# A change to a kernel

A Trainium2 kernel in raw Bass. Each change is traced through the code before it is run; then its result is given, and at the end why.

## The inputs

From the reference program:

~~~python
kernel_name = 'mk_adaln_ffn_d2_seqx_r2_a3fd0e'
~~~

The reference program's inputs, by name, type and shape:

~~~text
x: float32 [32, 128, 2048]
itok_B_3_7: int32 [32]
itok_B_0_7: int32 [32]
itok_B_2182_4065: int32 [32]
_lenS: int32 [32]
L0_cond_A: float32 [8, 2048, 16]
L0_cond_B: float32 [8, 16, 2048]
L0_ffn_up: float32 [16, 128, 512]
L0_ffn_down: float32 [16, 512, 128]
L0_ffn_perm: int32 [2048]
L1_cond_W_sess: float32 [8, 128, 256]
L1_cond_b_sess: float32 [8, 256]
L1_cond_W2: float32 [256, 128]
L1_cond_b2: float32 [128]
L1_ffn_qweight: int32 [2048, 1536]
L1_ffn_weight_scale: float32 [2048, 1]
L1_ffn_weight_zero_point: float32 [2048, 1]
L1_ffn_bias: float32 [2048]
~~~

## The kernel

This version passes the check below. Parts that the changes do not touch are left out, as marked.

~~~python
from contextlib import ExitStack
import numpy as np
import concourse.bass as bass
from concourse import mybir
# ... lines 5 to 10 stand in the diff
P = 128
B, C, D = 32, 128, 2048
NA, R = 8, 16
H, M = 16, 512
NS, HID = 8, 256
NK = D // P
GB = 4
GT = GB * C
NG = B // GB
HQ = 4
NQ = H // HQ
MT = M // P
KG = 7 * R
NIT = NQ * NG
# ... lines 25 to 30 stand in the diff
    if isinstance(i, int) and not 0 <= i2 < LAST:
        return None
# ... lines 33 to 44 stand in the diff
def build(nc, xT, adown, bdown, up, down, w_sess, b_sess, w2, b2, qw, dense, perm, perm_row,
          adapter, session, chan_len, time_len, ident, expand, rows, out):
    with ExitStack() as top:
        def sem(name):
            return top.enter_context(nc.semaphore(name))
        def sb(ctx, name, shape, dt):
            return ctx.enter_context(nc.sbuf_tensor(name, shape, dt))
# ... lines 52 to 58 stand in the diff
        rows_sb = sb(top, "rows_sb", [P, 2], F32)
        perm_sb = sb(top, "perm_sb", [P, NK], I32)
        shift = sb(top, "shift", [P, NK], I32)
        ysum = sb(top, "ysum", [P, STEPS], F32)
        dense_sb = sb(top, "dense_sb", [P, 3, NK], F32)
        nzero = sb(top, "nzero", [P, NK], F32)
        st01 = ExitStack()
        x_idx = sb(st01, "x_idx", [P, NIT, HQ], I32)
# ... lines 67 to 73 stand in the diff
        w2l = sb(st01, "w2l", [P, 2, P], F32R)
        dwt = sb(st01, "dwt", [P, HQ, 2, MT, P], F32R)
        gw = sb(st01, "gw", [P, HQ, NA, M], BF16)
        bxw = sb(st01, "bxw", [P, 2, GT], BF16)
        xt = sb(st01, "xt", [P, 2, HQ, GT], F32)
        psum = top.enter_context(nc.psum_tensor("psum", [P, 8, 512], F32))
        s_small = sem("small_loaded")
        s_tab = sem("tables_ready")
        s_up = sem("up_loaded")
# ... lines 83 to 95 stand in the diff
        s_bsp = sem("bx_split")
        s_bst = sem("bx_stored")
# ... lines 98 to 105 stand in the diff
        s_ph1 = sem("stage0_done")
        st0 = ExitStack()
        up_sb = sb(st0, "up_sb", [P, 2, M], F32)
# ... lines 109 to 130 stand in the diff
        cl_i = sb(st0, "cl_i", [P, B], I32)
        tl_i = sb(st0, "tl_i", [P, B], I32)
        pr_i = sb(st0, "pr_i", [P, D], I32)
        bs_sb = sb(st0, "bs_sb", [P, 2, NS], F32)
        seq = sb(st0, "seq", [P, NS, B], F32)
        pmod = sb(st0, "pmod", [P, NK], I32)
        st0.close()
        st1 = ExitStack()
        xch_ = sb(st1, "x1c_h", [P, 2, GB, HQ * P], F32R)
# ... lines 140 to 152 stand in the diff
        DN, TX, YP, TY = (psum[:, b, :] for b in range(4, 8))
# ... lines 154 to 163 stand in the diff
        s_gs = sem("gelu_split")
        s_dn = sem("down_product")
        s_x1 = sem("x1_ready")
        s_tx = sem("x1_turned")
# ... lines 168 to 170 left out
        s_gl1 = sem("mixer_gelu")
        s_gh1 = sem("mixer_high")
        s_gs1 = sem("mixer_split")
        s_m2 = sem("y_product")
        s_yb = sem("y_bias_added")
# ... lines 176 to 182 stand in the diff
        yr = sb(st2, "yr", [P, 4, GT], F32)
        yh = sb(st2, "yh", [P, 4, GT], F32R)
        yl = sb(st2, "yl", [P, 4, GT], F32R)
        ones = sb(st2, "ones", [P, P], F32)
# ... lines 187 to 213 left out
        def wait_y_used(eng, g, half, k):
            hh = 2 * g + half
            if k >= 4:
                wait(eng, s_yu, hh * (NK - 1) + k - 3)
            elif not (isinstance(hh, int) and hh == 0):
                if k < 3:
                    eng.wait_ge(s_yu, (hh - 1) * (NK - 1) + k + NK - 3)
# ... lines 221 to 225 left out
        def _(sp):
            for dst, src in ((perm_sb, perm), (ad_i, adapter), (se_i, session), (cl_i, chan_len),
                             (tl_i, time_len), (rows_sb, rows), (ident_sb, ident),
                             (expand_sb, expand), (pr_i, perm_row), (b2_sb, b2)):
                sp.dma_start(dst[:], src[:]).then_inc(s_small, 16)
            sp.dma_start(bs_sb[:].rearrange("p a b -> p (a b)"), b_sess[:]).then_inc(s_small, 16)
            sp.dma_start(dense_sb[:].rearrange("p a b -> p (a b)"), dense[:]).then_inc(s_small, 16)
            sp.dma_start(w2raw[:].rearrange("p a b -> p (a b)"), w2[:]).then_inc(s_small, 16)
# ... lines 234 to 258 stand in the diff
            for q in range(NQ):
                for hq in range(HQ):
                    h = q * HQ + hq
# ... lines 262 to 287 stand in the diff
            def load_half(g, half):
                for k in range(NK):
                    n = k % 4
                    it = g + NG * (k // HQ)
                    it = it if isinstance(it, int) else sp.snap(it)
                    wait(sp, s_ysp, (2 * g + half) * NK + k - 3)
                    sp.dma_start(yr[:, n, :],
                                 y_dram[bass.ds(it, 1), :, k % HQ, :].rearrange("o p t -> (o p) t")).then_inc(s_yld[n], 16)
                    if 6 <= k < 14 and not (isinstance(g, int) and g == 0 and half == 0):
                        load_x1(g, half, k - 6)
            def load_x1(g, half, n):
                row = g * D + (half - 1) * 8 * P + n * P
                row = row if isinstance(row, int) else sp.snap(row)
                if n == 0 and isinstance(g, int):
                    sp.wait_ge(s_qf, NK)
                wait(sp, s_o, (2 * g + half - 1) * 8 + n - 3)
                sp.dma_start(x1r[:, n % 4, :], x1_dram[bass.ds(row, P), :]).then_inc(s_x1l[n % 4], 16)
# ... lines 305 to 311 left out
            for n in range(8):
                sp.wait_ge(s_os[n], 16 * NG * 2)
        @block.gpsimd
        def _(pool):
            pool.wait_ge(s_small, SMALL)
            for k in range(NK):
                nc.gpsimd.indirect_dma_start(
                    arow[:, k, :], None, adown[:],
                    bass.IndirectOffsetOnAxis(ap=perm_sb[:, k:k + 1], axis=0)).then_inc(s_apg, 16)
            pool.wait_ge(s_apg, 16 * NK)
            pool.wait_ge(s_tab, 1)
            def gather_x(it, par, n):
                nc.gpsimd.tensor_copy(sx_idx[:, par, :], x_idx[:, bass.ds(it, 1), :].rearrange("p o h -> p (o h)")).then_inc(s_idx, 1)
                pool.wait_ge(s_idx, n)
                pool.sem_inc(s_seen, 1)
                for hq in range(HQ):
                    nc.gpsimd.indirect_dma_start(
                        xt[:, par, hq, :], None, xT[:],
                        bass.IndirectOffsetOnAxis(ap=sx_idx[:, par, hq:hq + 1], axis=0)).then_inc(s_xld[par], 16)
            def gather_w(it, par, n):
                nc.gpsimd.tensor_copy(sw_idx[:, par, :], w_idx[:, bass.ds(it, 1), :].rearrange("p o h -> p (o h)")).then_inc(s_idx, 1)
                pool.wait_ge(s_idx, n)
                pool.sem_inc(s_seen, 1)
                for b in range(GB):
# ... lines 336 to 372 stand in the diff
            pool.wait_ge(s_ph2, 4)
            for k in range(NK):
                wait(pool, s_qf, k - 1)
                nc.gpsimd.indirect_dma_start(
                    qraw[:, k % 2, :], None, qw[:],
                    bass.IndirectOffsetOnAxis(ap=perm_sb[:, k:k + 1], axis=0)).then_inc(s_q[k % 2], 16)
            with pool.Fori(0, 2 * NG) as hh:
                for n in range(8):
                    row = pool.snap(hh * 8 * P + n * P)
                    pool.wait_ge(s_o, hh * 8 + n + 1)
                    pool.sem_inc(s_seen, 1)
                    pool.dma_start(out[bass.ds(row, P), :], dt_[:, n, :]).then_inc(s_os[n], 16)
# ... lines 385 to 416 stand in the diff
            chosen = [None] * GB
            def hidden(i, k, part):
                u = U[(k + part) % 2]
                for m in range(2):
                    for b in range(GB):
                        col = (2 * part + m) * P
                        g_tile = gw[0:KG, k % HQ, bass.ds(chosen[b], 1), col:col + P].rearrange("p o m -> p (o m)")
# ... lines 424 to 430 stand in the diff
                if now:
                    if k % HQ == 0:
                        for b in range(GB):
                            col = (2 * i + k // HQ) * GB + b
# ... lines 435 to 438 left out
                    wait(pe, s_gl, 2 * s)
                    hidden(i, k, 0)
                if tx:
                    j = UNROLL * tx[0] + tx[1]
                    pe.wait_ge(s_x1, j + 1)
                    wait(pe, s_xl, j)
                    for b in range(GB):
                        mm = nc.tensor.transpose(TX[:, b * C:(b + 1) * C],
                                                 xt[:, tx[1] // HQ, tx[1] % HQ, b * C:(b + 1) * C], ident_sb[:])
                    mm.then_inc(s_tx, 1)
                if now:
# ... lines 450 to 460 stand in the diff
                    for m in range(MT):
                        for w, a in ((0, ah), (1, ah), (0, al)):
                            mm = nc.tensor.matmul(DN, dwt[:, hq, w, m, :], a[:, dn[1] % 2, m // 2, m % 2, :],
                                                  start=(n == 0), stop=(n == 3 * MT - 1))
                            n += 1
                    mm.then_inc(s_dn, 1)
                if ty:
# ... lines 468 to 476 stand in the diff
                    if b == 0:
                        pe.wait_ge(s_wld[par], 16 * GB * (m1[0] + 1))
                        pe.wait_ge(s_xl, v + GB)
                    if now:
                        pe.wait_ge(s_gl, 2 * s + 1)
                    else:
                        pe.wait_ge(s_gl, 2 * STEPS)
                        pe.wait_ge(s_gl1, v - 1)
                    u = U[k % 2]
                    for x in range(2):
                        n = 0
                        for w, a in ((0, xch_), (1, xch_), (0, xcl_)):
                            mm = nc.tensor.matmul(u[:, x, :], ws[:, par, b, w, x * P:(x + 1) * P],
                                                  a[:, par, b, :], start=(n == 0), stop=(n == 2))
                            n += 1
                    mm.then_inc(s_m1, 1)
                if m2:
# ... lines 494 to 503 stand in the diff
            pe.sem_inc(s_m2, CREDIT)
            step_loop(pe, step, 8)
            pe.sem_inc(s_ph2, 1)
            pe.wait_ge(s_ph2, 4)
            for b in range(B):
                pe.wait_ge(s_sd, b + 2)
                bank = b // GB
                mm = nc.tensor.matmul(psum[:, bank, b % GB * C:(b % GB + 1) * C], ones[:], sdiag[:, b % 2, :],
                                      start=True, stop=True)
                mm.then_inc(s_sm, 1)
            def dense_group(g):
                for half in range(2):
                    for k in range(NK):
                        pe.wait_ge(s_qf, k + 1)
                        pe.wait_ge(s_ysp, g * 2 * NK + half * NK + k + 1)
                        for n in range(8):
                            if k == 0:
                                if half == 0 and isinstance(g, int):
                                    pe.wait_ge(s_se, n + 1)
                                else:
                                    pe.wait_ge(s_t, g * NK + half * 8 + n - 7)
# ... lines 525 to 527 left out
                            mm = nc.tensor.matmul(psum[:, n, :], q_sb[:, k, col:col + P], yl[:, k % 4, :],
                                                  start=False, stop=(k == NK - 1))
                            if k == NK - 1:
                                mm.then_inc(s_acc, 1)
                            elif n == 7:
                                mm.then_inc(s_yu, 1)
# ... lines 534 to 537 left out
        def _(act):
            act.wait_ge(s_wsp, 1)
            act.dma_start(ws_dram[0:NS * C, :].rearrange("(s c) h -> c s h", c=C),
                          wsp[:].rearrange("p s x h -> p s (x h)").bitcast(F32)).then_inc(s_wst, 16)
            act.dma_start(ws_dram[NS * C:NS * C + 1, :], zrow[:]).then_inc(s_wst, 16)
            def prepare(g):
# ... lines 544 to 573 stand in the diff
                s = UNROLL * i + k
                wait(act, s_dn, s - 1)
# ... lines 576 to 582 stand in the diff
                if now:
                    act.wait_ge(s_u, 2 * s + 1)
                    gelu(i, k, 0)
                if tx:
                    j = UNROLL * tx[0] + tx[1]
                    act.wait_ge(s_tx, j + 1)
                    if tx[1] % HQ == 0:
                        wait(act, s_m1, j - HQ)
                    dst = xch_[:, tx[1] // HQ, :, tx[1] % HQ * P:(tx[1] % HQ + 1) * P]
                    nc.scalar.activation(dst, TX.rearrange("p (b t) -> p b t", b=GB), ACT.Copy).then_inc(s_xh, 1)
                if now:
                    act.wait_ge(s_u, 2 * s + 2)
                    gelu(i, k, 1)
# ... lines 596 to 603 stand in the diff
                    wait(act, s_gs1, v)
                    b = UNROLL * (m1[0] % (NG // 2)) + m1[1]
                    for x in range(2):
                        a = nc.scalar.activation(raw[:, 2, x, :], U[k % 2][:, x, :], ACT.Gelu,
                                                 bias=bias_v[:, x, bass.ds(b, 1)])
                    a.then_inc(s_gl1, 1)
# ... lines 610 to 627 stand in the diff
                act.wait_ge(s_sm, GB * (bank + 1))
                nc.scalar.activation(sum_sb[:, bank, :], psum[:, bank, :], ACT.Copy).then_inc(s_se, 1)
            def unpack(k):
                act.wait_ge(s_qb, k + 1)
                nc.scalar.activation(q_sb[:, k, :], qraw[:, k % 2, :], ACT.Copy).then_inc(s_qf, 1)
            def y_high(g, half, k):
                act.wait_ge(s_yld[k % 4], 16 * (8 * g + 4 * half + k // 4 + 1))
                wait_y_used(act, g, half, k)
                nc.scalar.activation(yh[:, k % 4, :], yr[:, k % 4, :], ACT.Copy).then_inc(s_yh, 1)
# ... lines 637 to 659 left out
        def _(dve):
# ... lines 661 to 690 left out
            v.tensor_tensor(wsp[:, :, 1, :], wraw[:], wsp[:, :, 0, :].bitcast(F32), ALU.subtract).then_inc(s_wsp, 1)
# ... lines 692 to 702 left out
            dve.wait_ge(s_tab, 1)
            dve.wait_ge(s_apg, 16 * NK)
            base = done
# ... lines 706 to 755 stand in the diff
                    wait(dve, s_ty, v3)
                    b = UNROLL * (ym_item[0] % (NG // 2)) + ym_item[1]
# ... lines 758 to 763 stand in the diff
                    low(k % 2, 0, s_gs)
                if tx:
                    j = UNROLL * tx[0] + tx[1]
                    dve.wait_ge(s_xh, j + 1)
                    cols = slice(tx[1] % HQ * P, (tx[1] % HQ + 1) * P)
                    par = tx[1] // HQ
                    v.tensor_tensor(xcl_[:, par, :, cols], TX.rearrange("p (b t) -> p b t", b=GB),
                                    xch_[:, par, :, cols].bitcast(F32), ALU.subtract).then_inc(s_xl, 1)
# ... lines 772 to 783 stand in the diff
            dve.sem_inc(s_ph2, 1)
            dve.wait_ge(s_ph2, 4)
            v.memset(ones[:], 1.0).then_inc(s_sd, 1)
            n_tot = 0
            ys = ysum[:].rearrange("p (q b) -> p q b", b=B)
            for a, b in ((ys[:, 0, :], ys[:, 1, :]), (ytot[:], ys[:, 2, :]), (ytot[:], ys[:, 3, :])):
                v.tensor_tensor(ytot[:], a, b, ALU.add).then_inc(s_tot, 1)
                n_tot += 1
                dve.wait_ge(s_tot, n_tot)
            for b in range(B):
                wait(dve, s_sm, b - 1)
                v.tensor_scalar(sdiag[:, b % 2, :], ident_sb[:], ytot[:, b:b + 1], None, ALU.mult).then_inc(s_sd, 1)
# ... lines 796 to 799 left out
            def y_low(g, half, k):
                dve.wait_ge(s_yh, (2 * g + half) * NK + k + 1)
                v.tensor_tensor(yl[:, k % 4, :], yr[:, k % 4, :], yh[:, k % 4, :].bitcast(F32),
                                ALU.subtract).then_inc(s_ysp, 1)
            def zero_point(g, half):
                last_g = g - 1 if half == 0 else g
                for n in range(8):
                    nn = 8 * (1 - half) + n
                    dve.wait_ge(s_acc, (2 * g + half - 1) * 8 + n + 1)
                    wait(dve, s_os[n], 16 * (2 * g + half - 1))
                    v.scalar_tensor_tensor(dt_[:, n, :], sum_sb[:, bass.ds(last_g, 1), :].rearrange("p o t -> p (o t)"),
                                           nzero[:, nn:nn + 1], psum[:, n, :], ALU.mult, ALU.add).then_inc(s_t, 1)
# ... lines 812 to 880 left out
~~~

## The check

Each version is built for the chip and then run in the instruction-level simulator with its race detector on. The run must end, and the outputs must be finite and agree with the reference within bounds. A version can fail by a data race, a semaphore race, a deadlock, NaN or inf, wrong values, a read of memory that it has not written, or a refusal by the build. The simulator fills memory that was never written with NaN and refuses most reads of bytes that still belong to an earlier tile. The race detector takes semaphore waits and drains, with what follows from them, as order. Queue order serves between TensorE's matmuls and transposes, except in the row-tile case below; on another engine it does not order a compute instruction's write after an earlier compute instruction's read, whatever the distance. It also counts as data races, when nothing orders them, two engines on one PSUM bank and 32-partition quadrant, reads included; two matmuls from different row tiles of one tiling mode into one bank and quadrant; and two Pool instructions in which different Q7 cores both read or both write the same 16 partitions, the cores being counted from each operand's start partition. A wait on an engine's compute instruction covers its earlier compute instructions. Most reads of SBUF or PSUM bytes last written under another tensor's name are refused, padding included.

## Change 1, to the kernel above

~~~diff
--- before.py
+++ after.py
@@ -5,6 +5,7 @@
 F32 = mybir.dt.float32
 F32R = mybir.dt.float32r
 BF16 = mybir.dt.bfloat16
+F16 = mybir.dt.float16
 I32 = mybir.dt.int32
 ALU = mybir.AluOpType
 ACT = mybir.ActivationFunctionType
@@ -25,6 +26,8 @@
 STEPS = NIT * HQ
 UNROLL = 8
 LAST = STEPS // UNROLL
+AHEAD = 2
+KC = NK // HQ
 CREDIT = 1
 def earlier(i, k, lag):
     i2, k2 = i + (k - lag) // UNROLL, (k - lag) % UNROLL
@@ -33,12 +36,15 @@
     return i2, k2
 def step_loop(engine, body, tail):
     for k in range(UNROLL):
-        body(0, k)
-    with engine.Fori(1, LAST) as i:
+        body(0, k, k // HQ + AHEAD)
+    with engine.Fori(1, (NG - AHEAD) // 2) as i:
         for k in range(UNROLL):
-            body(i, k)
+            body(i, k, 2 * i + (k // HQ + AHEAD))
+    with engine.Fori((NG - AHEAD) // 2, LAST) as i:
+        for k in range(UNROLL):
+            body(i, k, None)
     for k in range(tail):
-        body(LAST, k)
+        body(LAST, k, None)
 def wait(engine, sem, count):
     if not (isinstance(count, int) and count <= 0):
         engine.wait_ge(sem, count)
@@ -52,7 +58,6 @@
         g_dram = nc.dram_tensor("g_parts", [H, 3, R, NA, M], BF16).ap()
         bx_dram = nc.dram_tensor("bx_parts", [NG, P, GT], BF16).ap()
         ws_dram = nc.dram_tensor("ws_parts", [NS * C + 1, 2 * HID], F32).ap()
-        dw_dram = nc.dram_tensor("down_parts", [H, P, 2 * MT * P], F32).ap()
         y_dram = nc.dram_tensor("y_rows", [NIT, P, HQ, GT], F32).ap()
         x1_dram = nc.dram_tensor("x1_rows", [NG * D, GT], F32).ap()
         ident_sb = sb(top, "ident_sb", [P, P], F32)
@@ -67,7 +72,7 @@
         w_idx = sb(st01, "w_idx", [P, NIT, GB], I32)
         ad_v = sb(st01, "ad_v", [P, NIT, GB], I32)
         time_f = sb(st01, "time_f", [P, B], F32)
-        permrow_f = sb(st01, "permrow_f", [P, D], F32)
+        permrow_f = sb(st01, "permrow_f", [P, D], F16)
         bias_v = sb(st01, "bias_v", [P, 2, B], F32)
         b2_sb = sb(st01, "b2_sb", [P, 1], F32)
         w2h = sb(st01, "w2h", [P, 2, P], F32R)
@@ -83,13 +88,15 @@
         s_bld = sem("b_loaded")
         s_apg = sem("a_rows_loaded")
         s_acol = sem("a_tiles_picked")
-        s_xc = [sem(f"x_chunk_loaded{c}") for c in range(4)]
+        s_xc = [sem(f"x_chunk_loaded{c}") for c in range(2)]
         s_xcu = sem("x_chunk_used")
         s_draw = sem("down_loaded")
+        s_dpart = sem("down_part_made")
         s_gmm = sem("g_product")
         s_ghi = sem("g_high")
         s_gsp = sem("g_split")
         s_gst = sem("g_stored")
+        s_bxa = sem("bx_chunk_added")
         s_bxe = sem("bx_copied")
         s_sel = sem("select_ready")
         s_bxs = sem("bx_selected")
@@ -98,8 +105,6 @@
         s_wsp = sem("w_split")
         s_wst = sem("w_stored")
         s_dhi = sem("down_high")
-        s_dsp = sem("down_split")
-        s_dst = sem("down_stored")
         s_dv = sem("vector_step")
         s_bmid = sem("bx_middle")
         s_tot = sem("y_totals")
@@ -109,22 +114,13 @@
         arow = sb(st0, "arow", [P, NK, P], F32)
         acol = sb(st0, "acol", [P, 2, P], F32)
         zrow = sb(st0, "zrow", [1, 2 * HID], F32)
-        bcol = sb(st0, "bcol", [P, NK, P], F32)
-        xch = sb(st0, "xch", [P, 4, 4, GT], F32)
         gpart = sb(st0, "gpart", [P, 3, 2, M], BF16)
         grest = sb(st0, "grest", [P, 2, M], F32)
-        bx_sb = sb(st0, "bx_sb", [P, GT], F32)
-        bxp = sb(st0, "bxp", [P, 3, GT], BF16)
-        bxrest = sb(st0, "bxrest", [P, GT], F32)
-        sel = sb(st0, "sel", [P, GB, P], F32)
-        expand_sb = sb(st0, "expand_sb", [P, P], F32)
-        amask = sb(st0, "amask", [P, B], F32)
         cmask = sb(st0, "cmask", [P, B], F32)
         w_row = sb(st0, "w_row", [P, 2, B], F32)
         wraw = sb(st0, "wraw", [P, NS, HID], F32)
         wsp = sb(st0, "wsp", [P, NS, 2, HID], F32R)
-        draw = sb(st0, "draw", [P, 2, MT * P], F32)
-        dsp = sb(st0, "dsp", [P, 2, 2, MT * P], F32R)
+        draw0 = sb(st0, "draw0", [P, HQ, MT * P], F32)
         w2raw = sb(st0, "w2raw", [P, 2, P], F32)
         ad_i = sb(st0, "ad_i", [P, B], I32)
         se_i = sb(st0, "se_i", [P, B], I32)
@@ -140,13 +136,27 @@
         xcl_ = sb(st1, "x1c_l", [P, 2, GB, HQ * P], F32R)
         ws = sb(st1, "ws", [P, 2, GB, 2, HID], F32R)
         raw = sb(st1, "act_raw", [P, 3, 2, 512], F32)
-        ah = sb(st1, "act_h", [P, 2, 3, 2, 512], F32R)
-        al = sb(st1, "act_l", [P, 2, 3, 2, 512], F32R)
+        ah = sb(st1, "act_h", [P, 2, 2, 2, 512], F32R)
+        al = sb(st1, "act_l", [P, 2, 2, 2, 512], F32R)
+        mh = sb(st1, "mixer_h", [P, 2, 512], F32R)
+        ml = sb(st1, "mixer_l", [P, 2, 512], F32R)
         yb = sb(st1, "y_biased", [P, 512], F32)
         ym = sb(st1, "y_masked", [P, 512], F32)
-        yt = sb(st1, "y_turned", [P, 2, HQ, P], F32)
+        yt = sb(st1, "y_turned", [P, HQ, P], F32)
         sx_idx = sb(st1, "step_x_idx", [P, 2, HQ], I32)
         sw_idx = sb(st1, "step_w_idx", [P, 2, GB], I32)
+        stb = ExitStack()
+        bcol = sb(stb, "bcol", [P, NK, P], F32)
+        xch = sb(stb, "xch", [P, 2, KC // 2, GT], F32)
+        bx_sb = sb(stb, "bx_sb", [P, GT], F32)
+        bxp = sb(stb, "bxp", [P, 3, GT], BF16)
+        sel = sb(stb, "sel", [P, GB, P], F32)
+        expand_sb = sb(stb, "expand_sb", [P, P], F32)
+        amask = sb(stb, "amask", [P, B], F32)
+        stb.close()
+        stc = ExitStack()
+        draw = sb(stc, "draw", [P, HQ, MT * P], F32)
+        stc.close()
         st1.close()
         st01.close()
         U = [psum[:, 0:2, :], psum[:, 2:4, :]]
@@ -154,10 +164,11 @@
         s_gld = [sem(f"g_loaded{n}") for n in range(HQ)]
         s_bld1 = [sem(f"bx_loaded{n}") for n in range(2)]
         s_wld = [sem(f"w_loaded{n}") for n in range(2)]
-        s_dld = [sem(f"down_parts_loaded{n}") for n in range(HQ)]
+        s_dld = sem("down_parts_ready")
         s_xld = [sem(f"x_rows_loaded{n}") for n in range(2)]
         s_x1st = [sem(f"x1_rows_stored{n}") for n in range(2)]
         s_seen = sem("pool_waited")
+        s_sp_seen = sem("sync_waited")
         s_idx = sem("step_idx_ready")
         s_u = sem("hidden_product")
         s_gl = sem("gelu_done")
@@ -176,7 +187,7 @@
         s_ym = sem("y_mask_applied")
         s_ty = sem("y_turned_product")
         s_ye = sem("y_turned_copied")
-        s_yst = [sem(f"y_stored{n}") for n in range(2)]
+        s_yst = sem("y_stored")
         st2 = ExitStack()
         q_sb = sb(st2, "q_sb", [P, NK, D], F32R)
         sum_sb = sb(st2, "sum_sb", [P, NG, GT], F32)
@@ -234,25 +245,35 @@
             sp.dma_start(wraw[:], w_sess[:].rearrange("(s c) h -> c s h", c=C)).then_inc(s_small, 16)
             sp.dma_start(bcol[:], bdown.rearrange("(k p) r -> p k r", p=P)).then_inc(s_bld, 16)
             def load_chunk(g, c):
-                src = xT[bass.ds(g * D + c * 4 * P, 4 * P), :].rearrange("(k p) t -> p k t", p=P)
-                sp.dma_start(xch[:, c, :, :], src).then_inc(s_xc[c], 16)
-            def load_weights(g):
+                for h in range(2):
+                    row = g * D + (c * KC + h * (KC // 2)) * P
+                    row = row if isinstance(row, int) else sp.snap(row)
+                    wait(sp, s_xcu, 2 * (HQ * g + c) + h - 1)
+                    sp.dma_start(xch[:, h, :, :],
+                                 xT[bass.ds(row, KC // 2 * P), :].rearrange("(k p) t -> p k t", p=P)).then_inc(s_xc[h], 16)
+            def load_up(g):
+                g = g if isinstance(g, int) else sp.snap(g)
+                wait(sp, s_gmm, g)
                 sp.dma_start(up_sb[:].rearrange("p h m -> p (h m)"),
                              up[:, bass.ds(g * 2 * M, 2 * M)]).then_inc(s_up, 16)
-                sp.dma_start(draw[:].rearrange("p a m -> p (a m)"),
-                             down[:, bass.ds(g * 2 * MT * P, 2 * MT * P)]).then_inc(s_draw, 16)
-            load_weights(0)
-            for c in range(4):
+            def load_down(q, dst):
+                sp.dma_start(dst[:].rearrange("p a m -> p (a m)"),
+                             down[:, q * HQ * MT * P:(q + 1) * HQ * MT * P]).then_inc(s_draw, 16)
+            load_up(0)
+            load_chunk(0, 0)
+            load_down(0, draw0)
+            for c in range(1, HQ):
                 load_chunk(0, c)
-            with sp.Fori(1, NG) as g:
-                sp.wait_ge(s_gmm, g)
-                sp.wait_ge(s_dsp, g)
-                load_weights(g)
-                for c in range(4):
-                    sp.wait_ge(s_xcu, 4 * g - 3 + c)
-                    load_chunk(g, c)
-            def load_bx(g, par, free):
+            load_up(1)
+            for c in range(HQ):
+                load_chunk(1, c)
+            with sp.Fori(2, H // 2) as g:
+                load_up(g)
+            def load_bx(g, par, free, stored):
                 g = g if isinstance(g, int) else sp.snap(g)
+                if not (isinstance(stored, int) and stored == 0):
+                    wait(sp, s_bst, stored)
+                    sp.sem_inc(s_sp_seen, 1)
                 wait(sp, s_u, free)
                 sp.dma_start(bxw[:, par, :],
                              bx_dram[bass.ds(g, 1), :, :].rearrange("o p m -> (o p) m")).then_inc(s_bld1[par], 16)
@@ -262,26 +283,31 @@
                     wait(sp, s_u, 2 * (STEPS // NQ * q - HQ + 1 + hq) if q else 0)
                     if h % 2 == 0:
                         sp.wait_ge(s_gst, 48 * (h // 2 + 1))
-                        sp.wait_ge(s_dst, 16 * (h // 2 + 1))
                     for rep in range(4):
                         parts, lo, n = ((0, 2), 2 * R * rep, 2 * R) if rep < 3 else ((2, 3), 6 * R, R)
                         sp.dma_start(gw[lo:lo + n, hq, :, :].rearrange("p a m -> p (a m)"),
                                      g_dram[h, parts[0]:parts[1], :, :, :].rearrange("x r a m -> (x r) (a m)")).then_inc(s_gld[hq], 16)
-                    wait(sp, s_dn, (STEPS // NQ * q - HQ + 1 + hq) if q else 0)
-                    sp.dma_start(dwt[:, hq, :, :, :].rearrange("p x m d -> p (x m d)").bitcast(F32),
-                                 dw_dram[h, :, :]).then_inc(s_dld[hq], 16)
                 def iteration(j, par):
                     it = NG * q + 2 * j + par
                     if not (isinstance(j, int) and it == NIT - 1):
-                        load_bx((2 * j + par + 1) % NG, 1 - par, 2 * HQ * it)
+                        last = isinstance(j, int) and j == NG // 2 - 1 and par == 1
+                        load_bx((2 * j + par + 1) % NG, 1 - par, 2 * HQ * it, 0 if q or last else 64 * (it + 2))
+                    if q == 0 and not (isinstance(j, int) and j == NG // 2 - 1):
+                        for c in range(HQ):
+                            load_chunk(it + AHEAD, c)
                 if q == 0:
-                    sp.wait_ge(s_bst, 64 * NG)
-                    load_bx(0, 0, 0)
+                    load_bx(0, 0, 0, 64)
                 iteration(0, 0)
                 iteration(0, 1)
                 with sp.Fori(1, NG // 2 - 1) as j:
                     iteration(j, 0)
                     iteration(j, 1)
+                if q + 1 < NQ:
+                    if q == 0:
+                        sp.wait_ge(s_bst, 64 * NG)
+                    else:
+                        sp.wait_ge(s_dld, HQ * (q + 1))
+                    load_down(q + 1, draw)
                 iteration(NG // 2 - 1, 0)
                 iteration(NG // 2 - 1, 1)
             sp.wait_ge(s_ph2, 4)
@@ -336,37 +362,56 @@
                     nc.gpsimd.indirect_dma_start(
                         ws[:, par, b, :, :].rearrange("p x h -> p (x h)").bitcast(F32), None, ws_dram[:],
                         bass.IndirectOffsetOnAxis(ap=sw_idx[:, par, b:b + 1], axis=0)).then_inc(s_wld[par], 16)
-            def scatter_x1(it, par):
-                for hq in range(HQ):
-                    pool.wait_ge(s_x1, HQ * it + hq + 1)
-                    pool.sem_inc(s_seen, 1)
-                    nc.gpsimd.indirect_dma_start(
-                        x1_dram[:], bass.IndirectOffsetOnAxis(ap=sx_idx[:, par, hq:hq + 1], axis=0),
-                        xt[:, par, hq, :], None).then_inc(s_x1st[par], 16)
+            def scatter_x1(it, par, hq):
+                pool.wait_ge(s_x1, HQ * it + hq + 1)
+                pool.sem_inc(s_seen, 1)
+                nc.gpsimd.indirect_dma_start(
+                    x1_dram[:], bass.IndirectOffsetOnAxis(ap=sx_idx[:, par, hq:hq + 1], axis=0),
+                    xt[:, par, hq, :], None).then_inc(s_x1st[par], 16)
             pool.sem_inc(s_ph1, 1)
             gather_x(0, 0, 1)
             gather_x(1, 1, 2)
             enter_stage1(pool)
             pool.wait_ge(s_wst, 32)
             gather_w(0, 0, 3)
-            def iteration(it, par, first):
-                scatter_x1(it, par)
+            def down_parts(q, hq):
+                pool.wait_ge(s_draw, 16 * (q + 1))
+                nc.gpsimd.tensor_copy(dwt[:, hq, 0, :, :].rearrange("p m d -> p (m d)"), draw[:, hq, :]).then_inc(s_dpart, 1)
+                pool.wait_ge(s_dpart, (q - 1) * HQ + hq + 1)
+                nc.gpsimd.tensor_tensor(dwt[:, hq, 1, :, :].rearrange("p m d -> p (m d)"), draw[:, hq, :],
+                                        dwt[:, hq, 0, :, :].rearrange("p m d -> p (m d)").bitcast(F32),
+                                        ALU.subtract).then_inc(s_dld, 1)
+            def iteration(it, par, quad):
+                for hq in range(HQ):
+                    scatter_x1(it, par, hq)
+                    if quad is not None and quad + 1 < NQ:
+                        down_parts(quad + 1, hq)
                 if not (isinstance(it, int) and it >= NIT - 2):
                     pool.wait_ge(s_tx, HQ * (it + 1))
-                    pool.wait_ge(s_x1st[par], 16 * HQ * (first + 1))
+                    pool.wait_ge(s_x1st[par], 16 * HQ * ((it - par) // 2 + 1))
                     pool.sem_inc(s_seen, 1)
                     gather_x(it + 2, par, 2 * it + 4)
                 if not (isinstance(it, int) and it == NIT - 1):
                     wait(pool, s_m1, HQ * it)
                     pool.sem_inc(s_seen, 1)
                     gather_w(it + 1, 1 - par, 2 * it + 5 if not (isinstance(it, int) and it >= NIT - 2) else 2 * NIT)
-            iteration(0, 0, 0)
-            iteration(1, 1, 0)
-            with pool.Fori(1, NIT // 2 - 1) as j:
-                iteration(2 * j, 0, j)
-                iteration(2 * j + 1, 1, j)
-            iteration(NIT - 2, 0, 0)
-            iteration(NIT - 1, 1, 0)
+            def store_bx(g):
+                pool.wait_ge(s_bsp, g + 1)
+                pool.sem_inc(s_seen, 1)
+                for lo, part in ((0, 0), (32, 1), (64, 2), (96, 0)):
+                    pool.dma_start(bx_dram[bass.ds(g, 1), lo:lo + 32, :].rearrange("o p t -> (o p) t"),
+                                   bxp[lo:lo + 32, part, :]).then_inc(s_bst, 16)
+            for q in range(NQ):
+                def pair(j):
+                    for par in range(2):
+                        it = NG * q + 2 * j + par
+                        iteration(it, par, q if isinstance(j, int) and j == NG // 2 - 1 and par == 1 else None)
+                        if q == 0 and not (isinstance(j, int) and j == NG // 2 - 1):
+                            store_bx(it + AHEAD)
+                pair(0)
+                with pool.Fori(1, NG // 2 - 1) as j:
+                    pair(j)
+                pair(NG // 2 - 1)
             for par in range(2):
                 pool.wait_ge(s_x1st[par], 16 * HQ * NIT // 2)
             pool.sem_inc(s_ph2, 1)
@@ -385,32 +430,40 @@
         @block.tensor
         def _(pe):
             pe.wait_ge(s_bld, 16)
-            def adapter_rows(g):
+            def weights(g):
                 pe.wait_ge(s_up, 16 * g + 16)
                 pe.wait_ge(s_acol, g + 1)
                 wait(pe, s_gsp, g)
                 for n in range(2):
                     mm = nc.tensor.matmul(psum[:, n, :], acol[:, n, :], up_sb[:, n, :], start=True, stop=True)
                 mm.then_inc(s_gmm, 1)
-                wait(pe, s_bxe, g)
-                for k in range(NK):
-                    if k % 4 == 0:
-                        pe.wait_ge(s_xc[k // 4], 16 * g + 16)
-                    mm = nc.tensor.matmul(psum[:, 2, :], bcol[:, k, :], xch[:, k // 4, k % 4, :],
-                                          start=(k == 0), stop=(k == NK - 1))
-                    if k % 4 == 3:
+            def bx_chunk(g, c):
+                n = HQ * g + c
+                wait(pe, s_bxa, n)
+                for k in range(KC):
+                    h = k // (KC // 2)
+                    if k % (KC // 2) == 0:
+                        pe.wait_ge(s_xc[h], 16 * (n + 1))
+                    mm = nc.tensor.matmul(TY, bcol[:, c * KC + k, :], xch[:, h, k % (KC // 2), :],
+                                          start=(k == 0), stop=(k == KC - 1))
+                    if k % (KC // 2) == KC // 2 - 1:
                         mm.then_inc(s_xcu, 1)
-                pe.wait_ge(s_bxe, g + 1)
+            def bx_select(g):
+                pe.wait_ge(s_bxa, HQ * (g + 1))
                 pe.wait_ge(s_sel, g + 1)
-                wait(pe, s_bsp, g)
                 for b in range(GB):
-                    mm = nc.tensor.matmul(psum[:, 3, b * C:(b + 1) * C], sel[:, b, :],
+                    mm = nc.tensor.matmul(YP[:, b * C:(b + 1) * C], sel[:, b, :],
                                           bx_sb[:, b * C:(b + 1) * C], start=True, stop=True)
                 mm.then_inc(s_bxs, 1)
-            adapter_rows(0)
-            with pe.Fori(1, NG) as g:
-                adapter_rows(g)
-            pe.wait_ge(s_bsp, NG)
+            for g in range(AHEAD):
+                weights(g)
+                for c in range(HQ):
+                    bx_chunk(g, c)
+                bx_select(g)
+                pe.wait_ge(s_bxe, g + 1)
+            with pe.Fori(AHEAD, H // 2) as g:
+                weights(g)
+            pe.wait_ge(s_gsp, H // 2)
             pe.sem_inc(s_ph1, 1)
             enter_stage1(pe)
             adapters = ad_v[0:1, :, :].rearrange("p i b -> p (i b)")
@@ -424,7 +477,7 @@
                         mm = nc.tensor.matmul(u[:, m, b * C:(b + 1) * C], g_tile,
                                               bxw[0:KG, k // HQ, b * C:(b + 1) * C], start=True, stop=True)
                 mm.then_inc(s_u, 1)
-            def step(i, k):
+            def step(i, k, group):
                 s = UNROLL * i + k
                 now, dn, tx = earlier(i, k, 0), earlier(i, k, 1), earlier(i, k, 2)
                 m1, m2, ty = earlier(i, k, 6), earlier(i, k, 7), earlier(i, k, 8)
@@ -450,11 +503,15 @@
                     if earlier(i, k, 7):
                         pe.wait_ge(s_gl1, s - 6)
                     hidden(i, k, 1)
+                if group is not None:
+                    if ty:
+                        wait(pe, s_ye, UNROLL * ty[0] + ty[1] + CREDIT)
+                    bx_chunk(group, k % HQ)
                 if dn:
                     j = UNROLL * dn[0] + dn[1]
                     par, hq = dn[1] // HQ, dn[1] % HQ
                     if par == 0:
-                        pe.wait_ge(s_dld[hq], 16 * (dn[0] // (NG // 2) + 1))
+                        pe.wait_ge(s_dld, dn[0] // (NG // 2) * HQ + (hq + 1))
                     pe.wait_ge(s_gs, 2 * j + 2)
                     wait(pe, s_x1, j)
                     n = 0
@@ -468,9 +525,15 @@
                     v = UNROLL * ty[0] + ty[1]
                     pe.wait_ge(s_ym, v + 1)
                     wait(pe, s_ye, v + CREDIT)
+                    if group is not None:
+                        pe.wait_ge(s_bxa, HQ * group + k % HQ + 1)
                     for t in range(HQ):
                         mm = nc.tensor.transpose(TY[:, t * P:(t + 1) * P], ym[:, t * P:(t + 1) * P], ident_sb[:])
                     mm.then_inc(s_ty, 1)
+                if group is not None and k % HQ == HQ - 1:
+                    if m2:
+                        wait(pe, s_yb, UNROLL * m2[0] + m2[1])
+                    bx_select(group)
                 if m1:
                     v = UNROLL * m1[0] + m1[1]
                     par, b = m1[1] // GB, m1[1] % GB
@@ -494,10 +557,12 @@
                     v = UNROLL * m2[0] + m2[1]
                     pe.wait_ge(s_gs1, v + 1)
                     wait(pe, s_yb, v)
+                    if group is not None and k % HQ == HQ - 1:
+                        pe.wait_ge(s_bxe, group + 1)
                     n = 0
                     for x in range(2):
-                        for w, a in ((w2h, ah), (w2l, ah), (w2h, al)):
-                            mm = nc.tensor.matmul(YP, w[:, x, :], a[:, m2[1] % 2, 2, x, :],
+                        for w, a in ((w2h, mh), (w2l, mh), (w2h, ml)):
+                            mm = nc.tensor.matmul(YP, w[:, x, :], a[:, x, :],
                                                   start=(n == 0), stop=(n == 5))
                             n += 1
                     mm.then_inc(s_m2, 1)
@@ -544,30 +609,27 @@
                 act.wait_ge(s_gmm, g + 1)
                 wait(act, s_gst, 48 * g)
                 nc.scalar.activation(gpart[:, 0, :, :], psum[:, 0:2, :], ACT.Copy).then_inc(s_ghi, 1)
-                act.wait_ge(s_draw, 16 * g + 16)
-                wait(act, s_dst, 16 * g)
-                nc.scalar.activation(dsp[:, :, 0, :], draw[:], ACT.Copy).then_inc(s_dhi, 1)
                 act.wait_ge(s_gsp, g + 1)
                 for part in range(3):
                     act.dma_start(g_dram[bass.ds(2 * g, 2), part, :, :, :].rearrange("h r a m -> (r a) h m"),
                                   gpart[:, part, :, :]).then_inc(s_gst, 16)
-                act.wait_ge(s_dsp, g + 1)
-                act.dma_start(dw_dram[bass.ds(2 * g, 2), :, :].rearrange("h p x -> p h x"),
-                              dsp[:].rearrange("p h x m -> p h (x m)").bitcast(F32)).then_inc(s_dst, 16)
-                act.wait_ge(s_xcu, 4 * g + 4)
-                wait(act, s_bxs, g)
-                nc.scalar.activation(bx_sb[:], psum[:, 2, :], ACT.Copy).then_inc(s_bxe, 1)
+            def bx_copy(g):
+                act.wait_ge(s_bxs, g + 1)
+                nc.scalar.activation(bx_sb[:], YP, ACT.Copy).then_inc(s_bxe, 1)
+            for g in range(AHEAD):
+                prepare(g)
+                if g == 0:
+                    act.wait_ge(s_draw, 16)
+                    nc.scalar.activation(dwt[:, :, 0, :, :].rearrange("p h m d -> p h (m d)"), draw0[:],
+                                         ACT.Copy).then_inc(s_dhi, 1)
+                bx_copy(g)
                 act.wait_ge(s_bsp, g + 1)
                 for lo, part in ((0, 0), (32, 1), (64, 2), (96, 0)):
-                    act.dma_start(bx_dram[bass.ds(g, 1), lo:lo + 32, :].rearrange("o p t -> (o p) t"),
-                                  bxp[lo:lo + 32, part, :]).then_inc(s_bst, 16)
-            prepare(0)
-            with act.Fori(1, NG) as g:
+                    act.dma_start(bx_dram[g, lo:lo + 32, :], bxp[lo:lo + 32, part, :]).then_inc(s_bst, 16)
+            with act.Fori(AHEAD, H // 2) as g:
                 prepare(g)
             act.wait_ge(s_wst, 32)
-            act.wait_ge(s_gst, 48 * NG)
-            act.wait_ge(s_bst, 64 * NG)
-            act.wait_ge(s_dst, 16 * NG)
+            act.wait_ge(s_gst, 48 * (H // 2))
             act.sem_inc(s_ph1, 1)
             enter_stage1(act)
             def gelu(i, k, part):
@@ -576,7 +638,7 @@
                 nc.scalar.activation(ah[:, k % 2, part, :, :], U[(k + part) % 2], ACT.Gelu)
                 wait(act, s_gs, 2 * s - 1 + part)
                 nc.scalar.activation(raw[:, part, :, :], U[(k + part) % 2], ACT.Gelu).then_inc(s_gl, 1)
-            def step(i, k):
+            def step(i, k, group):
                 s = UNROLL * i + k
                 now, tx = earlier(i, k, 0), earlier(i, k, 2)
                 m1, m2, ty = earlier(i, k, 6), earlier(i, k, 7), earlier(i, k, 8)
@@ -596,8 +658,10 @@
                 if ty:
                     v = UNROLL * ty[0] + ty[1]
                     act.wait_ge(s_ty, v + 1)
-                    wait(act, s_yst[k % 2], 8 * (v - ty[1] % 2) + CREDIT)
-                    nc.scalar.activation(yt[:, k % 2, :, :].rearrange("p a b -> p (a b)"), TY, ACT.Copy).then_inc(s_ye, 1)
+                    wait(act, s_yst, 16 * v + CREDIT)
+                    nc.scalar.activation(yt[:].rearrange("p a b -> p (a b)"), TY, ACT.Copy).then_inc(s_ye, 1)
+                if group is not None and k % HQ == HQ - 1:
+                    bx_copy(group)
                 if m1:
                     v = UNROLL * m1[0] + m1[1]
                     act.wait_ge(s_m1, v + 1)
@@ -610,18 +674,16 @@
                 if ty:
                     act.wait_ge(s_ye, UNROLL * ty[0] + ty[1] + 1 + CREDIT)
                     y_dst = y_dram[bass.ds(2 * ty[0] + ty[1] // GB, 1), :, :, ty[1] % GB * C:(ty[1] % GB + 1) * C]
-                    act.dma_start(y_dst.rearrange("o p k t -> (o p) k t"), yt[:, k % 2, :, :]).then_inc(s_yst[k % 2], 16)
+                    act.dma_start(y_dst.rearrange("o p k t -> (o p) k t"), yt[:]).then_inc(s_yst, 16)
                 if m2:
                     v = UNROLL * m2[0] + m2[1]
                     act.wait_ge(s_m2, v + 1 + CREDIT)
                     wait(act, s_ym, v)
                     nc.scalar.activation(yb[:], YP, ACT.Identity, bias=b2_sb[:, 0:1]).then_inc(s_yb, 1)
             act.sem_inc(s_ye, CREDIT)
-            for n in range(2):
-                act.sem_inc(s_yst[n], CREDIT)
+            act.sem_inc(s_yst, CREDIT)
             step_loop(act, step, 8)
-            for n in range(2):
-                act.wait_ge(s_yst[n], 8 * STEPS + CREDIT)
+            act.wait_ge(s_yst, 16 * STEPS + CREDIT)
             act.sem_inc(s_ph2, 1)
             act.wait_ge(s_ph2, 4)
             for bank in range(NG):
@@ -706,50 +768,61 @@
             def prepare(g):
                 wait(dve, s_gmm, g)
                 v.tensor_copy(acol[:], arow[:, bass.ds(2 * g, 2), :]).then_inc(s_acol, 1)
-                wait(dve, s_bxs, g)
-                for b in range(GB):
-                    a = v.tensor_scalar(sel[:, b, :], expand_sb[:], amask[:, bass.ds(g * GB + b, 1)], None, ALU.mult)
-                a.then_inc(s_sel, 1)
                 dve.wait_ge(s_ghi, g + 1)
                 v.tensor_tensor(grest[:], psum[:, 0:2, :], gpart[:, 0, :, :], ALU.subtract).then_inc(s_dv, 1)
-                dve.wait_ge(s_dv, 4 * g + (base + 1))
+                dve.wait_ge(s_dv, 2 * g + (base + 1))
                 v.tensor_copy(gpart[:, 1, :, :], grest[:]).then_inc(s_dv, 1)
-                dve.wait_ge(s_dv, 4 * g + (base + 2))
+                dve.wait_ge(s_dv, 2 * g + (base + 2))
                 v.tensor_tensor(gpart[:, 2, :, :], grest[:], gpart[:, 1, :, :], ALU.subtract).then_inc(s_gsp, 1)
                 dve.wait_ge(s_gsp, g + 1)
-                dve.wait_ge(s_dhi, g + 1)
-                v.tensor_tensor(dsp[:, :, 1, :], draw[:], dsp[:, :, 0, :].bitcast(F32), ALU.subtract).then_inc(s_dsp, 1)
-                dve.wait_ge(s_bxs, g + 1)
+            def bx_add(g, c):
+                n = HQ * g + c
+                if c == 0:
+                    wait(dve, s_bxs, g)
+                    for b in range(GB):
+                        a = v.tensor_scalar(sel[:, b, :], expand_sb[:], amask[:, bass.ds(g * GB + b, 1)], None, ALU.mult)
+                    a.then_inc(s_sel, 1)
+                    wait(dve, s_bsp, g)
+                    dve.wait_ge(s_xcu, 2 * n + 2)
+                    v.tensor_copy(bx_sb[:], TY).then_inc(s_bxa, 1)
+                else:
+                    dve.wait_ge(s_bxa, n)
+                    dve.wait_ge(s_xcu, 2 * n + 2)
+                    v.tensor_tensor(bx_sb[:], bx_sb[:], TY, ALU.add).then_inc(s_bxa, 1)
+            def bx_parts(g):
+                dve.wait_ge(s_bxe, g + 1)
                 wait(dve, s_bst, 64 * g)
-                v.tensor_copy(bxp[:, 0, :], psum[:, 3, :]).then_inc(s_dv, 1)
-                dve.wait_ge(s_dv, 4 * g + (base + 3))
-                v.tensor_tensor(bxrest[:], psum[:, 3, :], bxp[:, 0, :], ALU.subtract).then_inc(s_dv, 1)
-                dve.wait_ge(s_dv, 4 * g + (base + 4))
-                v.tensor_copy(bxp[:, 1, :], bxrest[:]).then_inc(s_bmid, 1)
-                dve.wait_ge(s_bmid, g + 1)
-                v.tensor_tensor(bxp[:, 2, :], bxrest[:], bxp[:, 1, :], ALU.subtract).then_inc(s_bsp, 1)
-                dve.wait_ge(s_bsp, g + 1)
-            prepare(0)
-            with dve.Fori(1, NG) as g:
+                v.tensor_copy(bxp[:, 0, :], bx_sb[:]).then_inc(s_bmid, 1)
+                dve.wait_ge(s_bmid, 3 * g + 1)
+                v.tensor_tensor(bx_sb[:], bx_sb[:], bxp[:, 0, :], ALU.subtract).then_inc(s_bmid, 1)
+                dve.wait_ge(s_bmid, 3 * g + 2)
+                v.tensor_copy(bxp[:, 1, :], bx_sb[:]).then_inc(s_bmid, 1)
+                dve.wait_ge(s_bmid, 3 * g + 3)
+                v.tensor_tensor(bxp[:, 2, :], bx_sb[:], bxp[:, 1, :], ALU.subtract).then_inc(s_bsp, 1)
+            for g in range(AHEAD):
+                prepare(g)
+                for c in range(HQ):
+                    bx_add(g, c)
+                    if g == 0 and c == 0:
+                        dve.wait_ge(s_dhi, 1)
+                        v.tensor_tensor(dwt[:, :, 1, :, :].rearrange("p h m d -> p h (m d)"), draw0[:],
+                                        dwt[:, :, 0, :, :].rearrange("p h m d -> p h (m d)").bitcast(F32),
+                                        ALU.subtract).then_inc(s_dld, 1)
+                        dve.sem_inc(s_dld, HQ - 1)
+                bx_parts(g)
+            with dve.Fori(AHEAD, H // 2) as g:
                 prepare(g)
             dve.wait_ge(s_wsp, 1)
-            dve.wait_ge(s_dsp, NG)
+            dve.wait_ge(s_dld, HQ)
             dve.sem_inc(s_ph1, 1)
             enter_stage1(dve)
             def low(par, slot, done_sem):
                 v.tensor_tensor(al[:, par, slot, :, :], raw[:, slot, :, :],
                                 ah[:, par, slot, :, :].bitcast(F32), ALU.subtract).then_inc(done_sem, 1)
-            def step(i, k):
+            def step(i, k, group):
                 s = UNROLL * i + k
                 now, dn, tx = earlier(i, k, 0), earlier(i, k, 1), earlier(i, k, 2)
                 m2, ym_item = earlier(i, k, 7), earlier(i, k, 8)
-                if m2:
-                    v2 = UNROLL * m2[0] + m2[1]
-                    dve.wait_ge(s_gl1, v2 + 1)
-                    wait(dve, s_m2, v2 - 1 + CREDIT)
-                    v.tensor_copy(ah[:, m2[1] % 2, 2, :, :], raw[:, 2, :, :]).then_inc(s_gh1, 1)
-                    dve.wait_ge(s_gh1, v2 + 1)
-                    low(m2[1] % 2, 2, s_gs1)
                 if ym_item:
                     v3 = UNROLL * ym_item[0] + ym_item[1]
                     dve.wait_ge(s_yb, v3 + 1)
@@ -758,6 +831,13 @@
                     v.scalar_tensor_tensor(ym[:], permrow_f[:, bass.ds(ym_item[0] // (NG // 2) * HQ * P, HQ * P)],
                                            time_f[:, bass.ds(b, 1)], yb[:], ALU.is_lt, ALU.mult,
                                            accum_out=ysum[:, bass.ds(v3, 1)]).then_inc(s_ym, 1)
+                if m2:
+                    v2 = UNROLL * m2[0] + m2[1]
+                    dve.wait_ge(s_gl1, v2 + 1)
+                    wait(dve, s_m2, v2 + CREDIT)
+                    v.tensor_copy(mh[:], raw[:, 2, :, :]).then_inc(s_gh1, 1)
+                    dve.wait_ge(s_gh1, v2 + 1)
+                    v.tensor_tensor(ml[:], raw[:, 2, :, :], mh[:].bitcast(F32), ALU.subtract).then_inc(s_gs1, 1)
                 if now:
                     dve.wait_ge(s_gl, 2 * s + 1)
                     wait(dve, s_dn, s - 1)
@@ -772,12 +852,16 @@
                 if now:
                     dve.wait_ge(s_gl, 2 * s + 2)
                     low(k % 2, 1, s_gs)
+                if group is not None:
+                    bx_add(group, k % HQ)
                 if dn:
                     j = UNROLL * dn[0] + dn[1]
                     par, hq = dn[1] // HQ, dn[1] % HQ
                     dve.wait_ge(s_dn, j + 1)
                     dve.wait_ge(s_xld[par], 16 * HQ * (dn[0] + 1))
                     v.tensor_tensor(xt[:, par, hq, :], xt[:, par, hq, :], DN, ALU.add).then_inc(s_x1, 1)
+                if group is not None and k % HQ == HQ - 1:
+                    bx_parts(group)
             step_loop(dve, step, 8)
             for watched, count in ((s_x1, STEPS), (s_ym, STEPS), (s_xl, STEPS), (s_gs1, STEPS)):
                 dve.wait_ge(watched, count)
~~~

### Trace

1. The diff, in order, without judgement.
 - Constants: adds `F16`, `AHEAD = 2`, `KC = 4`. `step_loop` passes a third argument `group`: 2..7 over steps 0..23, then None.
 - DRAM and SBUF: `dw_dram` goes; `permrow_f` becomes F16; `xch` shrinks to two half-chunk slots; `draw0` joins `st0`; `mh`, `ml` replace slot 2 of `ah`, `al`; `yt` becomes single. `stb` (bcol, xch, bx_sb, bxp, sel, expand_sb, amask) and `stc` (draw) sit above `st1`.
 - Semaphores: `s_xc` x2, `s_dpart`, `s_bxa`, `s_sp_seen`, single `s_dld`, single `s_yst`; `s_dsp`, `s_dst` go.
 - SP: `load_chunk`, `load_up`, `load_down`; `load_bx` gains a `stored` wait; chunk loads move into `iteration` for q = 0.
 - Pool: `scatter_x1` per hq, `down_parts`, `store_bx`, the loop split by q.
 - - PE: `weights`; `bx_chunk` (TY, bank 7) and `bx_select` (YP, bank 6), these two also called inside `step`.
 - ACT: `bx_copy`, stores for two groups only, single `yt`.
 - DVE: `bx_add`, `bx_parts`, the mask block before the m2 block.

2. Space, since `stb` is live with `st0` and later with `st1`. Bytes per partition: `st0` sums to 69632. `st1` is 5*16384 + 12288 + 2*4096 + 3*2048 + 64 = 108608. As `st1` is larger, `stb` above it does not overlap `st0`. `stb` is 8192+8192+2048+3072+2048+512+128 = 24192. `st01` is about 75652, with `gw` 32768, `dwt` 16384 and `xt` 16384. The top stack is about 1416. Total 75652+1416+108608+24192 = 209868, plus a little alignment. The Trainium skill gives about 208 KiB usable per partition, 212992 bytes. About 3 KB remain, so it fits.

3. `draw` starts where `bcol` started and both are 8192 bytes. Could the load land while PE still reads `bcol`? `sp.wait_ge(s_bst, 64 * NG)` precedes `load_down(1, draw)`, and a store of group 7 follows its select, which follows its chunks. For later q, `s_dld >= HQ * (q + 1)` covers both Pool reads of `draw`. That closes it.

4. Does `down_parts` overwrite weights in use? It follows `scatter_x1(it, par, hq)`, whose wait on `s_x1` at `HQ * it + hq + 1` means DVE consumed that step's DN, so its matmuls finished. PE then waits `s_dld >= quad*HQ + hq + 1`; the first quad is covered by 1 + 3 from DVE. The counts match. Pool touches SBUF only, as the Trainium skill requires.

5. Chunk slots. Load m = 2n+h waits `s_xcu >= m-1`, so load m-2 in the same slot has been used. PE waits `s_xc[h] >= 16*(n+1)`. For n = 0, 1, 12 the targets are 16, 32, 208. One load per slot is in flight, so the counts are unambiguous.

6. Stage 0 progress. PE runs `weights(0)`, four chunks, `bx_select(0)`, then waits for `s_bxe`. DVE bx_add(0,0) waits `s_xcu >= 2`, then `s_dhi`, which ACT gives after `s_draw >= 16`. SP has issued `load_down(0, draw0)` before chunk 1. ACT `bx_copy(0)` waits for `s_bxs`, DVE `bx_parts(0)` for `s_bxe`, ACT stores for `s_bsp`. Group 1 repeats this. Nothing waits in a ring, and `s_bst` reaches 64*2 = 128. `bx_sb` passes DVE, PE, ACT, DVE through `s_bxa`, `s_bxs`, `s_bxe`, and returns through `s_bsp`.

7. Stage 1, SP, iteration 0: `load_bx(1, 1, 0, 128)` is met by the ACT stores. Then `load_chunk(2, c)` for c = 0..3 is issued as `s_xcu` allows. Steps 0..3 on PE consume chunks n = 8..11, and step 3 ends with `bx_select(2)`. ACT copies, DVE runs `bx_parts(2)`, which waits `s_bst >= 128`, and `s_bsp` becomes 3. This runs.

8. SP, iteration 1 (j = 0, par = 1): `load_bx(2, 0, 8, 64 * (1 + 2))`. The first thing there is `wait(sp, s_bst, stored)` with 192. Only after it come `load_chunk(it + AHEAD, c)`, that is `load_chunk(3, 0)` to `load_chunk(3, 3)`. Who raises `s_bst` from 128 to 192? ACT's stores stand in `for g in range(AHEAD)`, groups 0 and 1 only. The third group is Pool's `store_bx(2)`.

9. Pool order: `pair(0)` runs `iteration(0, 0, None)` and only then `store_bx(0 + AHEAD)`. `iteration(0)` calls `scatter_x1(0, 0, hq)` for four hq; the last waits `pool.wait_ge(s_x1, 4)`. It then waits `s_tx >= 4` as well. So group 2 reaches DRAM only once `s_x1` is 4 and `s_tx` is 4.

10. Where does `s_x1` reach 4? DVE increments it in the `dn` block after `dve.wait_ge(s_dn, j + 1)`. For item j = 3 that needs PE's down product of item 3. `earlier(0, 4, 1)` gives (0, 3), so PE makes that product in step 4. `s_tx >= 4` needs item 3 at lag 2, step 5.

11. PE step 4: `body(0, 4, 4 // 4 + 2)`, so group = 3. In program order: `hidden(i, k, 0)`, the transpose of item 2, `hidden(i, k, 1)`, then `bx_chunk(3, 0)`, and only below it `if dn:` with the DN matmuls. `bx_chunk(3, 0)` has n = 12 and waits `pe.wait_ge(s_xc[0], 16 * 13)`, 208. The loads so far are groups 0, 1 and 2, 12 chunks, so `s_xc[0]` stands at 192.

12. Could another path open the ring? Chunk 12 is loaded only by SP's iteration 1, after the 192 wait. `s_bst` has no other incrementer in the printed code, and no credit is added to it or to `s_x1`. PE waits execute in queue order, so the DN matmuls of item 3 cannot start before the wait on `s_xc[0]`. The ring is: SP waits for Pool's store of group 2; Pool waits for `s_x1 = 4`; DVE waits for `s_dn = 4`; PE waits for `s_xc[0] = 208`; SP has not issued that load. Timing does not alter it.

13. Remaining places, briefly. `yt` single: ACT waits `s_yst >= 16*v + 1`, so the previous store has landed. `mh`, `ml` are rewritten after `s_m2 >= v2 + 1`, so item v2-1's product is done. The F16 `permrow_f` holds integers below 2048 exactly if it holds permutation positions; its writer is left out. These places are mostly reached after the stop in any case.

14. Weighing: no fault of space, operand or ordering was found in stage 0 or steps 0 to 3, and the ring in step 12 is met on every schedule in the second iteration of stage 1. The forecast is a deadlock, with SP at `s_bst >= 192` and PE at `s_xc[0] >= 208`.

Verdict before the run: it deadlocks (chance of passing: 3 in 100).

### Result

The version deadlocked.

~~~text
DeadlockException: Deadlock detected!
simulate(): machine quiescent with 22 timeline(s) still parked — deadlock:
  Core 0: PL waits for DVE, DVE waits for PE, PE waits for SP, SP waits for PL.
  The program has branches, so an instruction said to be still to come may never run.
  Core 0: PL is stuck at I-1177 (EventSemaphore, just before kernel.py:368): x1_ready (Sem148) is 3 and must be >= 4. DVE I-10870 (TensorTensor, kernel.py:862) would add 1, but comes 2 instructions after I-10867, where DVE is stuck; 20 more instructions would add to it.
  Core 0: DVE is stuck at I-10867 (TensorCopy, kernel.py:787): x_chunk_used (Sem108) is 24 and must be >= 26. PE I-3829 (Matmult, kernel.py:447) would add 1, but comes 1 instruction after I-3828, where PE is stuck; 23 more instructions would add to it.
  Core 0: PE is stuck at I-3828 (Matmult, kernel.py:447): x_chunk_loaded0 (Sem106) is 192 and must be >= 208. SP I-161 (DMACopy, kernel.py:252) would add 16, but comes 2 instructions after I-157, where SP is stuck; 11 more instruction
~~~

## Trying a fix

Step 12 found this ring: PL lacks x1_ready 4, DVE x_chunk_used 26, PE x_chunk_loaded0 208; SP's own entry is cut. In `iteration`, the new `stored` wait precedes `load_chunk`. Group 3's chunks must be issued before SP waits for group 2's store; reordering SP suffices.

~~~diff
--- before.py
+++ after.py
@@ -290,10 +290,10 @@
                 def iteration(j, par):
                     it = NG * q + 2 * j + par
+                    if q == 0 and not (isinstance(j, int) and j == NG // 2 - 1):
+                        for c in range(HQ):
+                            load_chunk(it + AHEAD, c)
                     if not (isinstance(j, int) and it == NIT - 1):
                         last = isinstance(j, int) and j == NG // 2 - 1 and par == 1
                         load_bx((2 * j + par + 1) % NG, 1 - par, 2 * HQ * it, 0 if q or last else 64 * (it + 2))
-                    if q == 0 and not (isinstance(j, int) and j == NG // 2 - 1):
-                        for c in range(HQ):
-                            load_chunk(it + AHEAD, c)
                 if q == 0:
                     load_bx(0, 0, 0, 64)
~~~

The last chunk load of iteration `it` needs only PE's chunk of step `4*it+2`; `load_bx(it+1)` then feeds step `4*it+4`. Pool's store of group `it+1` needs x1 and `s_tx` at `4*it`, reached by step `4*it+1`, so the ring opens without dropping a wait. Counts and space stay. The risk is a second fault after step 4, where single `yt`, `mh`, `ml` and Pool's `down_parts` have not yet run; a pass is likelier than not. Chance of passing: 77 in 100.

The patched version stopped with an error in the simulator.

~~~text
RuntimeError: Attempt to update semaphore #120 bx_stored in software dma but it must start at 0 and instead its value is 128
~~~

### A second try, on top of the first

The first try's cause held: Pool passed `pool.wait_ge(s_x1, 4)` and reached `store_bx(2)`. A fault that the ring hid now shows. ACT's stores of groups 0 and 1, four DMAs each of 16, raise `s_bst` to 128. The change then lets Pool's `pool.dma_start` in `store_bx` increment the same `s_bst`; that is a software DMA, whose semaphore must be 0 at its first use, as the Trainium skill also asks in its DMA rules. The message names `bx_stored` and 128. One issuer is needed for that semaphore. Pool storing groups 0 and 1 too, before its `s_ph1` increment, keeps every count of `s_bst`; a second semaphore would split the waits of SP and DVE. The other printed semaphores of Pool's DMAs have Pool alone as issuer.

~~~diff
--- before.py
+++ after.py
@@ -369,4 +369,12 @@
                     x1_dram[:], bass.IndirectOffsetOnAxis(ap=sx_idx[:, par, hq:hq + 1], axis=0),
                     xt[:, par, hq, :], None).then_inc(s_x1st[par], 16)
+            def store_bx(g):
+                pool.wait_ge(s_bsp, g + 1)
+                pool.sem_inc(s_seen, 1)
+                for lo, part in ((0, 0), (32, 1), (64, 2), (96, 0)):
+                    pool.dma_start(bx_dram[bass.ds(g, 1), lo:lo + 32, :].rearrange("o p t -> (o p) t"),
+                                   bxp[lo:lo + 32, part, :]).then_inc(s_bst, 16)
+            for g in range(AHEAD):
+                store_bx(g)
             pool.sem_inc(s_ph1, 1)
             gather_x(0, 0, 1)
@@ -396,10 +404,4 @@
                     pool.sem_inc(s_seen, 1)
                     gather_w(it + 1, 1 - par, 2 * it + 5 if not (isinstance(it, int) and it >= NIT - 2) else 2 * NIT)
-            def store_bx(g):
-                pool.wait_ge(s_bsp, g + 1)
-                pool.sem_inc(s_seen, 1)
-                for lo, part in ((0, 0), (32, 1), (64, 2), (96, 0)):
-                    pool.dma_start(bx_dram[bass.ds(g, 1), lo:lo + 32, :].rearrange("o p t -> (o p) t"),
-                                   bxp[lo:lo + 32, part, :]).then_inc(s_bst, 16)
             for q in range(NQ):
                 def pair(j):
@@ -624,7 +626,4 @@
                                          ACT.Copy).then_inc(s_dhi, 1)
                 bx_copy(g)
-                act.wait_ge(s_bsp, g + 1)
-                for lo, part in ((0, 0), (32, 1), (64, 2), (96, 0)):
-                    act.dma_start(bx_dram[g, lo:lo + 32, :], bxp[lo:lo + 32, part, :]).then_inc(s_bst, 16)
             with act.Fori(AHEAD, H // 2) as g:
                 prepare(g)
~~~

Pool now raises `s_bst` from 0, and groups 0 and 1 still give 128, so the waits of SP at 64 and 128 and of DVE at `64*g` stand. In stage 0 Pool has only the gathers and `s_tab` before these stores, and DVE's `bx_parts(1)` needs just the first, so no ring arises. Space is unchanged. Risks are a race or late fault in `yt`, `mh` or `down_parts`, and left-out lines; a pass remains likelier. Chance of passing: 76 in 100.

The patched version passed the check.

The run confirms both patches together on the simulator, not on a chip; the first patch failed alone, and the second was not run alone. Together they cure both faults. They give up an early `load_bx` and ACT's share of the stores, and delay Pool's `s_ph1`. In the first try, "Group 3's chunks must be issued" is too wide: chunk 12 alone opens the ring at `it` = 1. For the later stores, at `it` = 2 to 5, the first two chunks of group `it + 2` do, since Pool then also waits for `s_m1` at `4*(it - 1)`.

## Why change 1 failed

Each queue stops at its own unmet wait, as the code's order shows. Before the change, all chunk loads and all stores into `bx_dram` finished in stage 0, and ACT alone raised `s_bst`. The simulator's refusal concerns a software DMA: `s_yst`, which ACT raises by `CREDIT` before its own DMAs, was accepted. What a chip does with a software DMA whose semaphore stands at 128 was not run. At the ring a chip would hang too (not run); the skill names unsatisfiable waits as a cause of hangs.

The trace in hindsight. The trace's forecast was right, by the right cause: step 8 decided it by placing `load_chunk(3, 0)` behind the 192 wait, and steps 9 to 11 closed the ring.

Step 12 is false in one link: "DVE waits for `s_dn = 4`". DVE never reaches that wait. In step 4, `bx_add(3, 0)` comes before the `dn` block, and DVE is parked there on `s_xcu`. PE is the engine it waits for either way.

Steps 8 and 9 saw ACT and Pool both raise `s_bst` but read only the count. The trace therefore missed the second fault, which the ring hid until the first patch. The doubts of step 13 are met by the pass of the patched version.

To carry over. When producer work is moved into a pipelined loop that runs ahead, check on each queue, with the first trips' counts, whether a wait for a later stage's result stands in front of the load which that later stage needs. Where the work also moves to the engine that issues software DMAs, check that their semaphore is 0 at the first of them, whether another issuer's DMAs or a plain increment could have raised it.
